# A change to a kernel

A Trainium2 kernel in Tile. Each change is traced through the code before it is run; then its result is given, and at the end why.

## The inputs

From the reference program:

~~~python
kernel_name = 'mk_adaln_attn_ffn_d1_seqx_r8_38d985'
~~~

The reference program's inputs, by name, type and shape:

~~~text
x: float32 [128, 32, 512]
itok_B_0_15: int32 [128]
itok_B_3_7: int32 [128]
L0_cond_weights: float32 [16, 32, 32]
L0_attn_w_qkv: float32 [1536, 512]
L0_attn_q_ln_w: float32 [512]
L0_attn_q_ln_b: float32 [512]
L0_attn_k_ln_w: float32 [512]
L0_attn_k_ln_b: float32 [512]
L0_attn_w_out: float32 [512, 512]
L0_cond2_weight: float32 [8, 512, 512]
L0_ffn_gate_w: float32 [512, 8]
L0_ffn_up_w: float32 [512, 1024]
L0_ffn_down_w: float32 [1024, 512]
L0_ffn_fc1_w: float32 [512, 256]
L0_ffn_fc2_w: float32 [256, 512]
L0_ffn_expert_w: float32 [256, 256]
L0_ffn_ln_gamma: float32 [512]
L0_ffn_ln_beta: float32 [512]
~~~

## The kernel

This version passes the check below.

~~~python
from contextlib import ExitStack
import numpy as np
import concourse.bass as bass
import concourse.tile as tile
from concourse import mybir
from concourse.bass import ds, ts
from concourse.masks import make_identity
from concourse._compat import with_exitstack
F32 = mybir.dt.float32
I32 = mybir.dt.int32
AF = mybir.ActivationFunctionType
ALU = mybir.AluOpType
AX = mybir.AxisListType
P = 128
B, S, D = 128, 32, 512
H, HD = 32, 16
NT = B * S
NTILE = NT // P
SEQ = P // S
DC = D // P
HC = H // DC
HQ = HC // 2
INT = 1024
FC = INT // P
LAT = 256
LC = LAT // P
NE = 8
NA = 8
NCOND = 16
GRP = 2
ROUT = (0, NE + D // 2, NE + D)
CLIP = 8.0
EPS = 1e-5
NEG = -1.0e30
@with_exitstack
def adaln_attn_ffn(
    ctx: ExitStack,
    tc: tile.TileContext,
    x: bass.AP,
    cond: bass.AP,
    adapter: bass.AP,
    cond_w: bass.AP,
    w_qkvT: bass.AP,
    ln_cols: bass.AP,
    w_outT: bass.AP,
    adapt_w: bass.AP,
    gate_w: bass.AP,
    up_w: bass.AP,
    down_w: bass.AP,
    fc1T: bass.AP,
    fc2_w: bass.AP,
    expertT: bass.AP,
    gamma: bass.AP,
    beta: bass.AP,
    attn_bias: bass.AP,
    masks: bass.AP,
    out: bass.AP,
):
    nc = tc.nc
    const = ctx.enter_context(tc.tile_pool(name="const", bufs=1))
    ps = ctx.enter_context(tc.tile_pool(name="ps", bufs=8, space=bass.MemoryType.PSUM))
    def bank(name):
        return ps.tile([P, 512], F32, tag="ps", name=name)
    ident = const.tile([P, P], F32, name="ident")
    make_identity(nc, ident)
    eps = const.tile([P, 1], F32, name="eps")
    nc.gpsimd.memset(eps, EPS)
    cond_b = const.tile([P, NTILE], I32, name="cond_b")
    nc.sync.dma_start(
        out=cond_b, in_=cond.unsqueeze(1).broadcast_to([SEQ, S, NTILE])
    )
    msk = const.tile([P, SEQ + HC], F32, name="msk")
    nc.scalar.dma_start(out=msk, in_=masks)
    chan = const.tile([P, NTILE], I32, name="chan")
    for j in range(SEQ):
        nc.gpsimd.iota(
            chan[j * S : (j + 1) * S, :], pattern=[[0, NTILE]], base=0, channel_multiplier=1
        )
    rows = const.tile([P, NTILE], I32, name="rows")
    nc.vector.scalar_tensor_tensor(
        out=rows, in0=cond_b, scalar=float(S), in1=chan, op0=ALU.mult, op1=ALU.add
    )
    m_seq = msk[:, 0:SEQ]
    m_half = const.tile([P, HQ], F32, name="m_half")
    nc.vector.tensor_tensor(
        out=m_half, in0=msk[:, SEQ : SEQ + HQ], in1=msk[:, SEQ + HQ : SEQ + HC], op=ALU.add
    )
    ids = const.tile([1, B], I32, name="ids")
    wqkv_sb = const.tile([P, DC, 3 * D], F32, name="wqkv_sb")
    lnc = const.tile([P, 4, DC], F32, name="lnc")
    qaff = const.tile([P, 2, DC], F32, name="qaff")
    bias_sb = const.tile([P, H * S], F32, name="bias_sb")
    wout_sb = const.tile([P, DC, D], F32, name="wout_sb")
    rout_sb = const.tile([P, DC, ROUT[2]], F32, name="rout_sb")
    up_sb = const.tile([P, DC, INT], F32, name="up_sb")
    down_sb = const.tile([P, FC, D], F32, name="down_sb")
    gam_sb = const.tile([P, D], F32, name="gam_sb")
    bet_sb = const.tile([P, D], F32, name="bet_sb")
    xp = ctx.enter_context(tc.tile_pool(name="xp", bufs=7))
    wp = ctx.enter_context(tc.tile_pool(name="wp", bufs=8))
    w1 = ctx.enter_context(tc.tile_pool(name="w1", bufs=1))
    w2 = ctx.enter_context(tc.tile_pool(name="w2", bufs=2))
    hp = ctx.enter_context(tc.tile_pool(name="hp", bufs=FC + 2))
    sm = ctx.enter_context(tc.tile_pool(name="sm", bufs=4))
    dram = ctx.enter_context(tc.tile_pool(name="dram", bufs=2, space=bass.MemoryType.DRAM))
    tiles = {}
    pairs = {}
    exp_t = wp.tile([P, LC, LAT], F32, tag="adw", name="exp_t")
    nc.scalar.dma_start(out=exp_t, in_=expertT.rearrange("(c p) f -> p c f", p=P))
    fc2_t = wp.tile([P, LC, D], F32, tag="adw", name="fc2_t")
    nc.scalar.dma_start(out=fc2_t, in_=fc2_w.rearrange("(c p) f -> p c f", p=P))
    fc1_t = w2.tile([P, LC, D], F32, tag="hT2", name="fc1_t")
    e2 = w2.tile([P, LC, D], F32, tag="hT2", name="e2")
    def routed_inner(l):
        pe2 = bank(f"pe2_{l}")
        for m in range(LC):
            nc.tensor.matmul(
                pe2, lhsT=exp_t[:, m, ts(l, P)], rhs=fc2_t[:, m, :],
                start=(m == 0), stop=(m == LC - 1),
            )
        nc.scalar.copy(e2[:, l, :], pe2)
    def routed_outer(c):
        pro = bank(f"pro_{c}")
        for l in range(LC):
            for g in range(DC):
                nc.tensor.matmul(
                    pro[ts(g, S), :],
                    lhsT=fc1_t[:, l, g * P + c * S : g * P + (c + 1) * S], rhs=e2[:, l, :],
                    start=(l == 0), stop=(l == LC - 1),
                )
        nc.scalar.copy(rout_sb[:, c, NE:], pro)
    def rstd_of(mv, n, name):
        std = sm.tile([P, n], F32, tag=f"std{n}", name=f"std_{name}")
        nc.scalar.activation(std, mv[:, :, 1], AF.Sqrt, bias=eps)
        r = sm.tile([P, n], F32, tag=f"rstd{n}", name=f"rstd_{name}")
        nc.vector.reciprocal(r, std)
        return r
    def load(t):
        x_t = xp.tile([P, D], F32, tag="x", name=f"x_{t}")
        nc.sync.dma_start(out=x_t, in_=x[ts(t, P), :])
        cw = sm.tile([P, S], F32, tag="cw", name=f"cw_{t}")
        nc.gpsimd.indirect_dma_start(
            out=cw,
            out_offset=None,
            in_=cond_w,
            in_offset=bass.IndirectOffsetOnAxis(ap=rows[:, t : t + 1], axis=0),
        )
        tiles[t] = {"x": x_t, "cw": cw}
    last_adapter_dma = []
    def load_adapters(t, cue=None):
        loads, regs = nc.values_load_multi_w_load_instructions(
            ids[0:1, ts(t, SEQ)], engines=[mybir.EngineType.SP], min_val=0, max_val=NA - 1
        )
        for ins in loads if last_adapter_dma else ():
            tc.add_manual_dep(
                ins.ins, last_adapter_dma[-1].ins.name,
                mybir.DependencyInfo(
                    mybir.DependencyClass.NoSync, mybir.DependencyReason.DATA
                ),
                reason="registers",
            )
        halves = []
        for half in range(2):
            row = []
            for j in range(SEQ):
                w = wp.tile([P, 2, D], F32, tag="adw", name=f"adw_{t}_{half}_{j}")
                dma = nc.sync.dma_start(
                    out=w.rearrange("p c o -> p (c o)"),
                    in_=adapt_w[ds(regs[j], 1), half, :, :].rearrange("a p f -> (a p) f"),
                )
                if cue is not None:
                    tc.add_manual_dep(
                        dma.ins, cue.ins.name,
                        mybir.DependencyInfo(
                            mybir.DependencyClass.Sync, mybir.DependencyReason.DATA
                        ),
                        reason="cue",
                    )
                    cue = None
                last_adapter_dma[:] = [dma]
                row.append(w)
            halves.append(row)
        tiles[t]["adw"] = halves
    def blend(t):
        s = tiles[t]
        s["blk"] = w2.tile([P, SEQ, S], F32, tag="blk", name=f"blk_{t}")
        nc.gpsimd.tensor_tensor(
            out=s["blk"],
            in0=s["cw"].unsqueeze(1).broadcast_to([P, SEQ, S]),
            in1=m_seq.unsqueeze(2).broadcast_to([P, SEQ, S]),
            op=ALU.mult,
        )
    def mix(t):
        s = tiles[t]
        pxc = bank(f"pxc_{t}")
        for c in range(DC):
            nc.tensor.matmul(
                pxc[:, ts(c, P)], lhsT=s["x"][:, ts(c, P)],
                rhs=s["blk"].rearrange("p a b -> p (a b)"), start=True, stop=True,
            )
        s["xcT"] = w2.tile([P, DC, P], F32, tag="xcT", name=f"xcT_{t}")
        nc.scalar.copy(s["xcT"].rearrange("p c n -> p (c n)"), pxc)
    def project(t, i, chunks=range(DC)):
        s = tiles[t]
        if chunks[0] == 0:
            if i == 0:
                s["qk"] = w2.tile([P, 2, D], F32, tag="qk", name=f"qk_{t}")
                s["v"] = w2.tile([P, D], F32, tag="v", name=f"v_{t}")
                s["mv"] = sm.tile([P, 2, 2], F32, tag="mv2", name=f"mv_{t}")
            s["pp", i] = bank(f"pqkv_{t}_{i}")
        for c in chunks:
            nc.tensor.matmul(
                s["pp", i], lhsT=s["xcT"][:, c, :], rhs=wqkv_sb[:, c, ts(i, D)],
                start=(c == 0), stop=(c == DC - 1),
            )
        if chunks[-1] < DC - 1:
            return
        nc.vector.tensor_scalar(
            out=s["qk"][:, i, :] if i < 2 else s["v"], in0=s["pp", i],
            scalar1=-CLIP, scalar2=CLIP, op0=ALU.max, op1=ALU.min,
        )
        if i < 2:
            st = sm.tile([P, 6], F32, tag="st", name=f"st_{t}_{i}")
            nc.vector.bn_stats(out=st, in_=s["qk"][:, i, :])
            nc.vector.bn_aggr(out=s["mv"][:, i, :], in_=st)
    def normalise(t):
        s = tiles[t]
        r = rstd_of(s["mv"], 2, f"qk_{t}")
        for i in range(2):
            nc.vector.tensor_scalar(
                out=s["qk"][:, i, :], in0=s["qk"][:, i, :],
                scalar1=s["mv"][:, i, 0:1], scalar2=r[:, i : i + 1],
                op0=ALU.subtract, op1=ALU.mult,
            )
    last_flip = []
    def after(ins, first):
        tc.add_manual_dep(
            ins.ins, first.ins.name,
            mybir.DependencyInfo(mybir.DependencyClass.NoSync, mybir.DependencyReason.DATA),
            reason="order",
        )
    def swap(srcs, name):
        n = len(srcs)
        blocks = w1.tile([P, DC, n, DC, S], F32, tag=f"blocks{n}", name=f"blocks_{name}")
        out = w1.tile([P, SEQ, n, DC, S], F32, tag=f"T{n}", name=f"T_{name}")
        for k, src in enumerate(srcs):
            last_flip[:] = [nc.vector.transpose(
                out=blocks[:, :, k], in_=src.rearrange("p (c i d) -> p i c d", c=DC, i=DC)
            )]
        away = dram.tile([SEQ, S, DC, n * P], F32, tag=f"away{n}", name=f"away_{name}")
        nc.sync.dma_start(
            out=away.rearrange("j d i n -> (j d) (i n)"),
            in_=blocks.rearrange("p i k c n -> p (i k c n)"),
        )
        for i in range(DC):
            nc.sync.dma_start(
                out=out[ts(i, S)].rearrange("p j k c n -> p j (k c n)"),
                in_=away[:, :, i].rearrange("j d n -> d j n"),
            )
        return out
    def flat(src, name):
        pt = bank(f"pt_{name}")
        for c in range(DC):
            nc.tensor.transpose(pt[:, ts(c, P)], src[:, ts(c, P)], ident)
        return pt.rearrange("p (c j n) -> p j c n", c=DC, j=SEQ)
    def turn(t):
        s = tiles[t]
        if t < 2 * GRP:
            s["T"] = w1.tile([P, SEQ, 2, DC, S], F32, tag="T2", name=f"T_qk_{t}")
            s["raw"] = [flat(s["qk"][:, i, :], f"{t}_{i}") for i in range(2)]
        else:
            s["T"] = swap([s["qk"][:, i, :] for i in range(2)], f"qk_{t}")
            s["raw"] = [s["T"][:, :, i] for i in range(2)]
    def scale(t):
        s = tiles[t]
        q, k = s["T"][:, :, 0], s["T"][:, :, 1]
        s["kx"] = w1.tile([P, DC, SEQ, HQ, S], F32, tag="kx", name=f"kx_{t}")
        for c in range(DC):
            nc.scalar.activation(
                k[:, :, c], s["raw"][1][:, :, c], AF.Identity,
                bias=lnc[:, 3, c : c + 1], scale=lnc[:, 2, c : c + 1],
            )
            kx = nc.vector.tensor_tensor(
                out=s["kx"][:, c],
                in0=k[:, :, c].unsqueeze(2).broadcast_to([P, SEQ, HQ, S]),
                in1=m_half.unsqueeze(1).unsqueeze(3).broadcast_to([P, SEQ, HQ, S]),
                op=ALU.mult,
            )
            if c == 0 and last_flip:
                after(kx, last_flip[-1])
        for c in range(DC):
            nc.scalar.activation(
                q[:, :, c], s["raw"][0][:, :, c], AF.Identity,
                bias=qaff[:, 1, c : c + 1], scale=qaff[:, 0, c : c + 1],
            )
    def scores(t):
        s = tiles[t]
        s["s"] = w1.tile([P, H, S], F32, tag="s", name=f"s_{t}")
        banks = [bank(f"psc_{t}_{r}") for r in range(2)]
        for c in range(DC):
            for b in range(SEQ):
                for r in range(2):
                    rows_r = slice(r * P // 2, (r + 1) * P // 2)
                    nc.tensor.matmul(
                        banks[r][ts(b, S), ts(c, HQ * S)],
                        lhsT=s["T"][rows_r, b, 0, c],
                        rhs=s["kx"][rows_r, c, b].rearrange("p h k -> p (h k)"),
                        start=True, stop=True,
                    )
        for r in range(2):
            nc.vector.tensor_tensor(
                out=s["s"].rearrange("p (c r h) k -> p r c (h k)", c=DC, r=2)[:, r],
                in0=banks[r].rearrange("p (c n) -> p c n", c=DC),
                in1=bias_sb.rearrange("p (c r n) -> p r c n", c=DC, r=2)[:, r],
                op=ALU.add,
            )
    def exponent(t):
        s = tiles[t]
        mx = sm.tile([P, H], F32, tag="mx", name=f"mx_{t}")
        s["mx"] = nc.vector.tensor_reduce(out=mx, in_=s["s"], axis=AX.X, op=ALU.max)
        nc.gpsimd.tensor_tensor(
            out=s["s"], in0=s["s"], in1=mx.unsqueeze(2).broadcast_to([P, H, S]),
            op=ALU.subtract,
        )
        s_flat = s["s"].rearrange("p h k -> p (h k)")
        nc.scalar.activation(s_flat, s_flat, AF.Exp)
    def share(t):
        s = tiles[t]
        den = sm.tile([P, H], F32, tag="den", name=f"den_{t}")
        nc.vector.tensor_reduce(out=den, in_=s["s"], axis=AX.X, op=ALU.add)
        rden = sm.tile([P, H], F32, tag="rden", name=f"rden_{t}")
        nc.vector.reciprocal(rden, den)
        nc.gpsimd.tensor_tensor(
            out=s["s"], in0=s["s"], in1=rden.unsqueeze(2).broadcast_to([P, H, S]), op=ALU.mult
        )
    def flip(t):
        s = tiles[t]
        s["pT"] = w1.tile([P, H, S], F32, tag="pT", name=f"pT_{t}")
        nc.vector.transpose(
            out=s["pT"].rearrange("p h q -> p (h q)"),
            in_=s["s"].rearrange("p h k -> p (h k)"),
        )
    def spread(t):
        s = tiles[t]
        s["vx"] = []
        for half in range(2):
            vx = w2.tile([P, H // 2, SEQ, HD], F32, tag="vx", name=f"vx_{t}_{half}")
            nc.gpsimd.tensor_tensor(
                out=vx,
                in0=s["v"][:, ts(half, D // 2)].rearrange("p (h d) -> p h d", d=HD).unsqueeze(2)
                .broadcast_to([P, H // 2, SEQ, HD]),
                in1=m_seq.unsqueeze(1).unsqueeze(3).broadcast_to([P, H // 2, SEQ, HD]),
                op=ALU.mult,
            )
            s["vx"].append(vx)
    def weigh(t):
        s = tiles[t]
        po = bank(f"po_{t}")
        for h in range(H):
            nc.tensor.matmul(
                po[ts(h % 4, S), :].rearrange(
                    "p (e b i d) -> p e i b d", e=DC, b=SEQ, d=HD
                )[:, h // 8, h // 4 % 2],
                lhsT=s["pT"][:, h, :],
                rhs=s["vx"][h // (H // 2)][:, h % (H // 2)],
                start=True, stop=True,
            )
        s["aT"] = w1.tile([P, DC, SEQ, S], F32, tag="aT", name=f"aT_{t}")
        nc.vector.transpose(
            out=s["aT"].rearrange("p e b q -> p (e b q)"), in_=po
        )
    def attend(t):
        s = tiles[t]
        pw = bank(f"pw_{t}")
        for g in range(4):
            nc.tensor.matmul(
                pw, lhsT=s["aT"][:, g].rearrange("p b q -> p (b q)"), rhs=wout_sb[:, g, :],
                start=(g == 0), stop=(g == 3),
            )
        nc.vector.tensor_tensor(out=s["x"], in0=s["x"], in1=pw, op=ALU.add)
    def turn_x(t):
        s = tiles[t]
        if t < GRP:
            s["xT"] = w1.tile([P, SEQ, 1, DC, S], F32, tag="T1", name=f"T_x_{t}")[:, :, 0]
            nc.scalar.copy(s["xT"], flat(s["x"], f"{t}_x"))
        else:
            s["xT"] = swap([s["x"]], f"x_{t}")[:, :, 0]
        nc.gpsimd.tensor_tensor(out=s["x"], in0=s["x"], in1=bet_sb, op=ALU.add)
    def adapt(t):
        s = tiles[t]
        if t % GRP == 0:
            pairs[t // GRP] = {
                "hT": w2.tile([P, DC, GRP * P], F32, tag="hT2", name=f"hT2_{t}"),
                "acts": [],
            }
        pad = bank(f"pad_{t}")
        for j in range(SEQ):
            for c in range(DC):
                for g in range(DC):
                    nc.tensor.matmul(
                        pad[ts(g, S), ts(j, P)], lhsT=s["xT"][:, j, c],
                        rhs=s["adw"][c // 2][j][:, c % 2, ts(g, P)],
                        start=(c == 0), stop=(c == DC - 1),
                    )
        nc.vector.transpose(
            out=pairs[t // GRP]["hT"][:, :, ts(t % GRP, P)].rearrange(
                "p e (j n) -> p e j n", j=SEQ
            ),
            in_=pad.rearrange("p (j e d) -> p e j d", j=SEQ, d=S),
        )
    def route(t, half):
        s = tiles[t]
        hT = pairs[t // GRP]["hT"]
        n = ROUT[half + 1] - ROUT[half]
        pr = bank(f"pr_{t}_{half}")
        for c in range(DC):
            nc.tensor.matmul(
                pr[:, :n], lhsT=hT[:, c, ts(t % GRP, P)],
                rhs=rout_sb[:, c, ROUT[half] : ROUT[half + 1]],
                start=(c == 0), stop=(c == DC - 1),
            )
        if half == 0:
            top = sm.tile([P, 8], F32, tag="top", name=f"top_{t}")
            nc.vector.max(out=top, in_=pr[:, :NE])
            s["gs"] = sm.tile([P, 1], F32, tag="gs", name=f"gs_{t}")
            nc.vector.tensor_tensor(out=s["gs"], in0=top[:, 0:1], in1=top[:, 1:2], op=ALU.add)
            s["y"] = w2.tile([P, D], F32, tag="y", name=f"y_{t}")
            nc.scalar.activation(s["y"][:, : n - NE], pr[:, NE:n], AF.Copy, scale=s["gs"])
        else:
            nc.scalar.activation(s["y"][:, D - n :], pr[:, :n], AF.Copy, scale=s["gs"])
    def up(g, f):
        pair = pairs[g]
        pu = bank(f"pu_{g}_{f}")
        for c in range(DC):
            nc.tensor.matmul(
                pu[:, : GRP * P], lhsT=up_sb[:, c, ts(f, P)], rhs=pair["hT"][:, c, :],
                start=(c == 0), stop=(c == DC - 1),
            )
        a = hp.tile([P, GRP * P], F32, tag="act", name=f"act_{g}_{f}")
        nc.scalar.activation(a, pu[:, : GRP * P], AF.Relu)
        nc.gpsimd.tensor_tensor(out=a, in0=a, in1=a, op=ALU.mult)
        pair["acts"].append(a)
    def down(t, quarter):
        s = tiles[t]
        if quarter == 0:
            s["pd"] = bank(f"pd_{t}")
        for f in range(2 * quarter, 2 * quarter + 2):
            nc.tensor.matmul(
                s["pd"], lhsT=pairs[t // GRP]["acts"][f][:, ts(t % GRP, P)],
                rhs=down_sb[:, f, :], start=(f == 0), stop=(f == FC - 1),
            )
    def total(t):
        s = tiles[t]
        y = s["y"]
        nc.vector.tensor_tensor(out=y, in0=y, in1=s["pd"], op=ALU.add)
        st = sm.tile([P, 6], F32, tag="st", name=f"stf_{t}")
        nc.vector.bn_stats(out=st, in_=y)
        mv = s["mvf"] = sm.tile([P, 1, 2], F32, tag="mv1", name=f"mvf_{t}")
        nc.vector.bn_aggr(out=mv[:, 0, :], in_=st)
    def finish(t):
        s = tiles.pop(t)
        y, mv = s["y"], s["mvf"]
        r = rstd_of(mv, 1, f"f_{t}")
        nc.vector.scalar_tensor_tensor(
            out=y, in0=y, scalar=mv[:, 0, 0:1], in1=gam_sb, op0=ALU.subtract, op1=ALU.mult
        )
        nc.vector.scalar_tensor_tensor(
            out=y, in0=y, scalar=r, in1=s["x"], op0=ALU.mult, op1=ALU.add
        )
        eng = nc.sync if t >= NTILE - GRP else nc.gpsimd
        eng.dma_start(out=out[ts(t, P), :], in_=y)
    load(0)
    for cols in ((0, 1), (2,)):
        for c in range(DC):
            for i in cols:
                nc.sync.dma_start(
                    out=wqkv_sb[:, c, ts(i, D)], in_=w_qkvT[c * P : (c + 1) * P, ts(i, D)]
                )
    load(1)
    for l in range(LC):
        routed_inner(l)
    blend(0)
    blend(1)
    mix(0)
    for c in range(DC):
        for i in range(2):
            project(0, i, (c,))
    normalise(0)
    project(0, 2)
    nc.sync.dma_start(out=lnc, in_=ln_cols)
    nc.vector.tensor_scalar_mul(qaff, lnc[:, 0:2, :], float(HD) ** -0.5)
    nc.sync.dma_start(out=fc1_t, in_=fc1T.rearrange("(c p) f -> p c f", p=P))
    nc.sync.dma_start(out=bias_sb, in_=attn_bias)
    nc.sync.dma_start(out=ids, in_=adapter)
    load(2)
    for i in range(DC):
        nc.sync.dma_start(
            out=wout_sb[ts(i, S), :, :], in_=w_outT[:, i, :].rearrange("(e r) o -> r e o", r=S)
        )
    load_adapters(0)
    load(3)
    load(4)
    nc.sync.dma_start(out=bet_sb, in_=beta.broadcast_to([P, D]))
    for g in range(DC):
        nc.sync.dma_start(
            out=rout_sb[ts(g, S), :, :NE], in_=gate_w[:, g, :].rearrange("(e d) n -> d e n", d=S)
        )
    for g in range(DC):
        nc.sync.dma_start(
            out=up_sb[ts(g, S), :, :],
            in_=up_w[g * P : (g + 1) * P, :].rearrange("(e d) f -> d e f", d=S),
        )
    mix(1)
    project(1, 0)
    turn(0)
    scale(0)
    spread(0)
    project(1, 1)
    routed_outer(0)
    routed_outer(1)
    scores(0)
    exponent(0)
    normalise(1)
    routed_outer(2)
    routed_outer(3)
    turn(1)
    project(1, 2)
    blend(2)
    share(0)
    mix(2)
    project(2, 0)
    scale(1)
    flip(0)
    project(2, 1)
    weigh(0)
    spread(1)
    scores(1)
    attend(0)
    exponent(1)
    normalise(2)
    project(2, 2)
    turn_x(0)
    turn(2)
    blend(3)
    mix(3)
    project(3, 0)
    share(1)
    scale(2)
    adapt(0)
    flip(1)
    scores(2)
    exponent(2)
    load_adapters(1, tiles[2]["mx"])
    nc.sync.dma_start(out=down_sb, in_=down_w.rearrange("(c p) f -> p c f", p=P))
    nc.sync.dma_start(out=gam_sb, in_=gamma.broadcast_to([P, D]))
    project(3, 1)
    weigh(1)
    spread(2)
    blend(4)
    route(0, 0)
    normalise(3)
    attend(1)
    share(2)
    turn(3)
    scale(3)
    turn_x(1)
    flip(2)
    route(0, 1)
    def when(ok, step, *args):
        if ok:
            step(*args)
    for t in range(GRP, NTILE + GRP):
        here, ahead, two = t < NTILE, t + 1 < NTILE, t + 2 < NTILE
        g = t // GRP - 1
        def fill(i):
            if t % GRP == 0:
                up(g, i)
            else:
                down(g * GRP + i // 4, i % 4)
        when(t + 3 < NTILE, load, t + 3)
        when(here, weigh, t)
        when(t <= NTILE, adapt, t - 1)
        when(ahead, scores, t + 1)
        when(ahead, exponent, t + 1)
        if here:
            load_adapters(t, tiles[t + 1]["mx"] if ahead else None)
        when(t > GRP and t % GRP == 0, finish, t - GRP - 1)
        when(t > GRP, route, t - GRP, 0)
        when(two, mix, t + 2)
        fill(0)
        when(two, project, t + 2, 0)
        when(ahead, share, t + 1)
        when(two, project, t + 2, 1)
        when(ahead, flip, t + 1)
        when(two, normalise, t + 2)
        when(two, turn, t + 2)
        when(here, attend, t)
        when(here, turn_x, t)
        fill(1)
        fill(2)
        fill(3)
        when(t % GRP, total, g * GRP)
        when(ahead, project, t + 1, 2)
        when(ahead, spread, t + 1)
        when(t + 3 < NTILE, blend, t + 3)
        when(t % GRP, finish, g * GRP)
        when(two, scale, t + 2)
        when(t > GRP, route, t - GRP, 1)
        for i in range(4, 8):
            fill(i)
        when(t % GRP, total, g * GRP + 1)
    finish(NTILE - 1)
def _attn_bias():
    m = np.arange(1, H + 1, dtype=np.float32) * np.float32(8.0 / H)
    slopes = np.float32(1.0) / np.power(np.float32(2.0), m)
    pos = np.arange(S)
    rel = pos[None, :] - pos[:, None]
    one = np.where(
        rel[:, None, :] <= 0,
        slopes[None, :, None] * rel[:, None, :].astype(np.float32),
        np.float32(NEG),
    ).astype(np.float32)
    return np.tile(one.reshape(S, H * S), (SEQ, 1))
def _masks():
    p = np.arange(P)
    seq = (p[:, None] // S == np.arange(SEQ)[None, :]).astype(np.float32)
    head = (p[:, None] // HD == np.arange(HC)[None, :]).astype(np.float32)
    return np.concatenate([seq, head], axis=1)
def kernel(
    x, itok_B_0_15, itok_B_3_7, L0_cond_weights, L0_attn_w_qkv, L0_attn_q_ln_w, L0_attn_q_ln_b,
    L0_attn_k_ln_w, L0_attn_k_ln_b, L0_attn_w_out, L0_cond2_weight, L0_ffn_gate_w, L0_ffn_up_w,
    L0_ffn_down_w, L0_ffn_fc1_w, L0_ffn_fc2_w, L0_ffn_expert_w, L0_ffn_ln_gamma, L0_ffn_ln_beta,
):
    import concourse.bacc as bacc
    from concourse.bass_utils import run_bass_kernel_spmd
    cols = np.stack(
        [np.asarray(a).reshape(DC, P).T
         for a in (L0_attn_q_ln_w, L0_attn_q_ln_b, L0_attn_k_ln_w, L0_attn_k_ln_b)],
        axis=1,
    )
    ad = np.asarray(L0_cond2_weight).transpose(0, 2, 1).reshape(NA, 2, 2, P, D)
    ad = ad.transpose(0, 1, 3, 2, 4).reshape(NA, 2, P, 2 * D)
    wo = np.asarray(L0_attn_w_out).T.reshape(H // 4, 4, HD, D)
    wo = wo.transpose(0, 2, 1, 3).reshape(P, 4, D)
    ins = {
        "x": np.asarray(x).reshape(NT, D),
        "cond": np.asarray(itok_B_0_15).reshape(NTILE, SEQ).T,
        "adapter": np.asarray(itok_B_3_7).reshape(1, B),
        "cond_w": np.asarray(L0_cond_weights).reshape(NCOND * S, S),
        "w_qkvT": np.asarray(L0_attn_w_qkv).T,
        "ln_cols": cols,
        "w_outT": wo,
        "adapt_w": ad,
        "gate_w": np.asarray(L0_ffn_gate_w).reshape(DC, P, NE).transpose(1, 0, 2),
        "up_w": np.asarray(L0_ffn_up_w),
        "down_w": np.asarray(L0_ffn_down_w),
        "fc1T": np.asarray(L0_ffn_fc1_w).T,
        "fc2_w": np.asarray(L0_ffn_fc2_w),
        "expertT": np.asarray(L0_ffn_expert_w).T,
        "gamma": np.asarray(L0_ffn_ln_gamma).reshape(1, D),
        "beta": np.asarray(L0_ffn_ln_beta).reshape(1, D),
        "attn_bias": _attn_bias(),
        "masks": _masks(),
    }
    nc = bacc.Bacc("TRN2", target_bir_lowering=False, num_devices=1)
    arrays, args = {}, []
    for name, a in ins.items():
        a = np.ascontiguousarray(a)
        arrays[f"in_{name}"] = a
        args.append(
            nc.dram_tensor(f"in_{name}", a.shape, mybir.dt.from_np(a.dtype), kind="ExternalInput").ap()
        )
    out = nc.dram_tensor("out", (NT, D), F32, kind="ExternalOutput").ap()
    with tile.TileContext(nc) as tc:
        adaln_attn_ffn(tc, *args, out)
    r = run_bass_kernel_spmd(nc, [arrays], core_ids=[0])
    return r.results[0]["out"].reshape(B, S, D)
~~~

## The check

Each version is built for the chip and then run in the instruction-level simulator with its race detector on. The run must end, and the outputs must be finite and agree with the reference within bounds. A version can fail by a data race, a semaphore race, a deadlock, NaN or inf, wrong values, a read of memory that it has not written, or a refusal by the build. The simulator fills memory that was never written with NaN and refuses most reads of bytes that still belong to an earlier tile. Tile gives a tile its slot at its first write; tiles of one tag take their slots in the order in which the code first writes them, while other ready work may be reordered; a deadlock over slots is found when the kernel is built.

## Change 1, to the kernel above

~~~diff
--- before.py
+++ after.py
@@ -66,7 +66,7 @@
     eps = const.tile([P, 1], F32, name="eps")
     nc.gpsimd.memset(eps, EPS)
     cond_b = const.tile([P, NTILE], I32, name="cond_b")
-    nc.sync.dma_start(
+    nc.scalar.dma_start(
         out=cond_b, in_=cond.unsqueeze(1).broadcast_to([SEQ, S, NTILE])
     )
     msk = const.tile([P, SEQ + HC], F32, name="msk")
@@ -81,10 +81,6 @@
         out=rows, in0=cond_b, scalar=float(S), in1=chan, op0=ALU.mult, op1=ALU.add
     )
     m_seq = msk[:, 0:SEQ]
-    m_half = const.tile([P, HQ], F32, name="m_half")
-    nc.vector.tensor_tensor(
-        out=m_half, in0=msk[:, SEQ : SEQ + HQ], in1=msk[:, SEQ + HQ : SEQ + HC], op=ALU.add
-    )
     ids = const.tile([1, B], I32, name="ids")
     wqkv_sb = const.tile([P, DC, 3 * D], F32, name="wqkv_sb")
     lnc = const.tile([P, 4, DC], F32, name="lnc")
@@ -105,10 +101,19 @@
     dram = ctx.enter_context(tc.tile_pool(name="dram", bufs=2, space=bass.MemoryType.DRAM))
     tiles = {}
     pairs = {}
+    idle = hp.tile([P, GRP * P], F32, tag="act", name="idle")[:, :P]
+    nc.vector.memset(idle, 1.0)
+    pi = bank("pi")
+    for i in range(14):
+        nc.tensor.matmul(pi[:, :P], lhsT=idle, rhs=idle, start=True, stop=True)
+    m_half = const.tile([P, HQ], F32, name="m_half")
+    nc.vector.tensor_tensor(
+        out=m_half, in0=msk[:, SEQ : SEQ + HQ], in1=msk[:, SEQ + HQ : SEQ + HC], op=ALU.add
+    )
     exp_t = wp.tile([P, LC, LAT], F32, tag="adw", name="exp_t")
     nc.scalar.dma_start(out=exp_t, in_=expertT.rearrange("(c p) f -> p c f", p=P))
     fc2_t = wp.tile([P, LC, D], F32, tag="adw", name="fc2_t")
-    nc.scalar.dma_start(out=fc2_t, in_=fc2_w.rearrange("(c p) f -> p c f", p=P))
+    nc.sync.dma_start(out=fc2_t, in_=fc2_w.rearrange("(c p) f -> p c f", p=P))
     fc1_t = w2.tile([P, LC, D], F32, tag="hT2", name="fc1_t")
     e2 = w2.tile([P, LC, D], F32, tag="hT2", name="e2")
     def routed_inner(l):
@@ -486,6 +491,7 @@
         for i in range(2):
             project(0, i, (c,))
     normalise(0)
+    mix(1)
     project(0, 2)
     nc.sync.dma_start(out=lnc, in_=ln_cols)
     nc.vector.tensor_scalar_mul(qaff, lnc[:, 0:2, :], float(HD) ** -0.5)
@@ -510,7 +516,6 @@
             out=up_sb[ts(g, S), :, :],
             in_=up_w[g * P : (g + 1) * P, :].rearrange("(e d) f -> d e f", d=S),
         )
-    mix(1)
     project(1, 0)
     turn(0)
     scale(0)
@@ -524,10 +529,10 @@
     routed_outer(2)
     routed_outer(3)
     turn(1)
+    blend(2)
+    mix(2)
     project(1, 2)
-    blend(2)
     share(0)
-    mix(2)
     project(2, 0)
     scale(1)
     flip(0)
@@ -538,32 +543,32 @@
     attend(0)
     exponent(1)
     normalise(2)
+    blend(3)
+    mix(3)
     project(2, 2)
     turn_x(0)
     turn(2)
-    blend(3)
-    mix(3)
     project(3, 0)
     share(1)
     scale(2)
     adapt(0)
     flip(1)
+    weigh(1)
     scores(2)
     exponent(2)
     load_adapters(1, tiles[2]["mx"])
     nc.sync.dma_start(out=down_sb, in_=down_w.rearrange("(c p) f -> p c f", p=P))
     nc.sync.dma_start(out=gam_sb, in_=gamma.broadcast_to([P, D]))
     project(3, 1)
-    weigh(1)
     spread(2)
     blend(4)
+    attend(1)
+    normalise(3)
     route(0, 0)
-    normalise(3)
-    attend(1)
     share(2)
+    turn_x(1)
     turn(3)
     scale(3)
-    turn_x(1)
     flip(2)
     route(0, 1)
     def when(ok, step, *args):
~~~

### Trace

1. Diff in order.
 - `cond_b` load: sync queue to scalar queue.
 - `m_half` definition moved below the pools; same `const` tile, same `msk` operands.
 - New `idle` (`hp`, tag `act`, 128 of 256 columns), a VectorE memset, bank `pi` (tag `ps`), 14 matmuls.
 - `fc2_t` load: scalar to sync.
 - `mix(1)` moved before `project(0, 2)`.
 - `blend(2)`, `mix(2)` before `project(1, 2)`; `blend(3)`, `mix(3)` before `project(2, 2)`.
 - `weigh(1)` before `scores(2)`; `attend(1)`, `normalise(3)` before `route(0, 0)`; `turn_x(1)` before `turn(3)`.

2. Queue swaps. `cond_b` is read by `rows`, and `rows` by the gather in `load`. Does anything rely on the old queue's order? No: the reader is a VectorE instruction on the tile, so Tile gives it a DMA wait. Both queues are HWDGE and the copies are plain int32 and fp32. `fc2_t` heads the sync queue; its slot in `adw` (8) is the second, after `exp_t`. `load_adapters(0)` needs 8 slots, so its last two wait for `routed_inner`, which needs `exp_t` and `fc2_t`; both are issued earlier, so no cycle.

3. `m_half`: first read in `scale(0)`, through the closure, long after `nc.vector.tensor_tensor(out=m_half, ...)`. `msk` is loaded before. The shape remains [128, 16] and no byte is added. Defining it after other pools open affects only the trace position; `w1` and `w2` tiles are likewise requested while later pools are open.

4. `idle`: `nc.vector.memset(idle, 1.0)` fills columns 0..127; the matmuls read exactly [128,128] as both operands, so no unwritten column is read. The output `pi[:, :P]` is 128 fp32, 512 bytes of a 2 KiB bank. Do 14 writes to the same bank race? They are all TensorE, full-array, `start=True`; the Trainium skill's PSUM page says matmuls start and complete in program order. No engine reads `pi`; values 128.0 go nowhere. `act` has 10 slots; `idle` holds one and has no accessor after the 14th matmul, so `up(0, 0..7)` finds room. `pi` likewise returns one of 8 banks.

5. `xcT` has 2 slots. Order of first writes: 0, 1, 2, 3, 4.
 - `mix(1)` before `project(0, 2)`: the second slot is free; `xcT_0` stays intact for `project(0, 2)`.
 - `mix(2)` before `project(1, 2)`: needs the slot of `xcT_0`, whose last reader `project(0, 2)` is already written. `project(1, 2)` reads `xcT_1`, in the other slot.
 - `mix(3)` before `project(2, 2)`: takes `xcT_1`'s slot, last read by `project(1, 2)`, earlier. `xcT_2` survives.
 - Loop t=2: `mix(4)` takes `xcT_2`'s slot after `project(2, 2)`; `project(3, 2)` reads `xcT_3` afterwards. Later trips are unchanged.

6. `blk` has 2 slots: `blend(2)` needs `mix(0)` done, `blend(3)` needs `mix(1)`, `blend(4)` needs `mix(2)`; all are earlier. `cw` 2 and 3 come from `load(2)`, `load(3)`, both written before.

7. `weigh(1)` early. It reads `pT_1` from `flip(1)`, the line above, and `vx_1` from `spread(1)`, earlier. `aT` has one slot: `aT_0` is finished at `attend(0)`, earlier; `aT_1` is held to `attend(1)`, and `weigh(2)` comes in the loop. `s` has one slot: `s_2` in `scores(2)` follows `flip(1)`. `spread(2)` takes both `vx` slots after `weigh(1)`. All close.

8. `attend(1)`, `normalise(3)`, `turn_x(1)`. `normalise(3)` follows `project(3, 1)`, which fills `mv[:, 1]`. `T1` has one slot: `T_x_0` is last read in `adapt(0)`, earlier, so `T_x_1` can be written. `turn_x(1)` follows `attend(1)`, so it sees the residual. `T2` for `scale(3)` waits on `scores(2)`, earlier. `route(0, 0)` reads `hT2_0` from `adapt(0)`, earlier.

9. Banks: can 8 be held with a release only later? Between `turn(1)` and `scale(1)` two `pt` banks are held, plus one transient for `mix(2)`, `project(1, 2)` or `project(2, 0)`: 3. Between `turn(2)` and `scale(2)`: two plus `project(3, 0)`, 3. During `scores(2)`: two. At the start `pqkv_0_0` and `_0_1` are retired before `pxc_1`. Well below 8. As every first write in code order finds a slot whose readers are all earlier, the earliest unscheduled instruction can always go.

10. Weighing: no tag order closes a cycle, no read precedes its write, and arithmetic order per tile is unchanged. The riskiest new access is `mix(2)` writing the `xcT` slot before `project(1, 2)`; it is closed by `project(0, 2)` being the last reader of that slot. The forecast is a pass.

Verdict before the run: it passes the check (chance of passing: 93 in 100).

### Result

The version passed the check.

## Why change 1 passed

A near version read memory that it had not written, or went out of bounds:

~~~text
RuntimeError: Attempt to read data for sbuf tensor msk_70 (id: 9) accessed memory that's uninitialized
~~~

From that version to this one:

~~~diff
--- before.py
+++ after.py
@@ -71,4 +71,5 @@
     )
     msk = const.tile([P, SEQ + HC], F32, name="msk")
+    nc.scalar.dma_start(out=msk, in_=masks)
     chan = const.tile([P, NTILE], I32, name="chan")
     for j in range(SEQ):
@@ -81,8 +82,4 @@
     )
     m_seq = msk[:, 0:SEQ]
-    m_half = const.tile([P, HQ], F32, name="m_half")
-    nc.vector.tensor_tensor(
-        out=m_half, in0=msk[:, SEQ : SEQ + HQ], in1=msk[:, SEQ + HQ : SEQ + HC], op=ALU.add
-    )
     ids = const.tile([1, B], I32, name="ids")
     wqkv_sb = const.tile([P, DC, 3 * D], F32, name="wqkv_sb")
@@ -110,7 +107,10 @@
     for i in range(14):
         nc.tensor.matmul(pi[:, :P], lhsT=idle, rhs=idle, start=True, stop=True)
+    m_half = const.tile([P, HQ], F32, name="m_half")
+    nc.vector.tensor_tensor(
+        out=m_half, in0=msk[:, SEQ : SEQ + HQ], in1=msk[:, SEQ + HQ : SEQ + HC], op=ALU.add
+    )
     exp_t = wp.tile([P, LC, LAT], F32, tag="adw", name="exp_t")
     nc.scalar.dma_start(out=exp_t, in_=expertT.rearrange("(c p) f -> p c f", p=P))
-    nc.scalar.dma_start(out=msk, in_=masks)
     fc2_t = wp.tile([P, LC, D], F32, tag="adw", name="fc2_t")
     nc.sync.dma_start(out=fc2_t, in_=fc2_w.rearrange("(c p) f -> p c f", p=P))
@@ -584,6 +584,6 @@
                 down(g * GRP + i // 4, i % 4)
         when(t + 3 < NTILE, load, t + 3)
+        when(here, weigh, t)
         when(t <= NTILE, adapt, t - 1)
-        when(here, weigh, t)
         when(ahead, scores, t + 1)
         when(ahead, exponent, t + 1)
~~~

The easiest place to break was `m_half`, which this change moves: its `nc.vector.tensor_tensor` reads `msk`, and only a load of `msk` written earlier in the code gives it data. Here `nc.scalar.dma_start(out=msk, in_=masks)` stands directly after the `msk` tile, ahead of every reader, so the later `m_half` line gets a dependency on a finished load.

In the near version that load stood after `exp_t`'s load, while `m_half` kept its old place above it. At that point nothing had written `msk`, so no write existed for the read to wait on; the later load could only be ordered after the read. The message, a read of `msk_70` that is "uninitialized", fits exactly. It names the tensor but not the reader; the printed lines give it as the `m_half` operation, the only `msk` reader written before that load.

The deciding rule, that a read depends only on writes already in the code, comes from Tile's tracking of access history; that uninitialized reads are refused comes from the message. The kernel before the change was protected by the same load line, in the same place. The near version on a chip is not run, and this pass says nothing about the chip.

The trace in hindsight. The forecast was right. One detail of step 3 is false: `m_half` is [128, 4], not [128, 16], since `HQ = HC // 2` with HC = 32 // 4 = 8; the shape is the same before and after the change, so the forecast does not depend on it. Step 3 decided it, with "`msk` is loaded before", though it did not quote the load line, and step 10 ranked the `xcT` slot as the riskiest access instead. Recounted: `adw` has 8 slots, two taken by `exp_t` and `fc2_t`, so the last two of eight adapter tiles wait; `act` has FC + 2 = 10; `pi[:, :P]` is 128 fp32, 512 bytes. The pass shows that the slot orders of steps 5 to 8 close and that the banks do not deadlock; the bank counts of step 9 come from reading the code, not from the run. No step rested on left-out lines.

To carry over. When a change moves a load or its first reader in Tile code, check that the write of the tile is still written above every read of it, since a read depends only on writes already in the code.
